# A change to a kernel

A Trainium2 kernel in raw Bass. Each change is traced through the code before it is run; then its result is given, and at the end why.

## The kernel

This version passes the check below. Lines that stand in the diff are not repeated here, as marked.

~~~python
import concourse.bass as bass
from concourse import mybir
from contextlib import ExitStack
P = 128
BATCH, D = 512, 128
TABLES = 26
TILES = BATCH // P
# ... lines 8 to 14 stand in the diff
TABLE_ROWS = 1024
ROW_BLOCKS = TABLE_ROWS // P
TURN = 4
TURNS = -(-N_GATHERED // TURN)
SPAN = FEATURES // 2
PACKED = SPAN + 1
QUADS = 4
SCALAR_QUADS = 2
CHUNKS = 4
GROUPS = P // QUADS // CHUNKS
K_TILES = -(-PACKED // QUADS)
GRAM_ROWS = (QUADS - 1) * SLOTS + FEATURES
A, B = 0, 1
SCALAR_BLOCKS = 1
VECTOR_BLOCKS = ROW_BLOCKS - SCALAR_BLOCKS
STAGE_RING = 3
SPLIT_RING = 2
# ... lines 32 to 39 stand in the diff
def from_b(i, r):
    return i <= r < i + SPAN
def packed_pair(i, r):
    if from_b(i, r):
        return r, i + SPAN
# ... lines 45 to 91 stand in the diff
    ctx = ExitStack()
    with ctx:
        def sb(name, shape, dt):
            return ctx.enter_context(nc.sbuf_tensor(name, shape, dt))
        def psum(name, shape):
            return ctx.enter_context(nc.psum_tensor(name, shape, f32))
# ... lines 98 to 107 stand in the diff
        table_hi = sb("table_hi", [P, SPLIT_RING, ROW_BLOCKS, D], f32r)
        table_lo = sb("table_lo", [P, SPLIT_RING, ROW_BLOCKS, D], f32r)
        ids_bc = sb("ids_bc", [P, 2, BATCH], f16)
        distance = sb("distance", [P, SCALAR_BLOCKS, BATCH], f16)
        minus_row_no = sb("minus_row_no", [P, ROW_BLOCKS], f32)
        onehot = sb("onehot", [P, 2, ROW_BLOCKS, BATCH], f32r)
        eT = sb("eT", [P, BATCH, SLOTS], f32)
        denseT = sb("denseT", [P, TILES, QUADS, P // QUADS], f32)
        pairs = sb("pairs", [P, 2, K_TILES, QUADS, P // QUADS], f32)
        b_mask = sb("b_mask", [P, K_TILES, P // CHUNKS], i32)
        denseT_hi = sb("denseT_hi", [P, TILES, P], f32r)
        denseT_lo = sb("denseT_lo", [P, TILES, P], f32r)
        pairs_hi = sb("pairs_hi", [P, K_TILES, QUADS, P // QUADS], f32r)
        pairs_lo = sb("pairs_lo", [P, K_TILES, QUADS, P // QUADS], f32r)
        wd = sb("wd", [P, H1], f32)
        w1_hi = sb("w1_hi", [P, K_TILES + 1, H1], f32r)
        w1_lo = sb("w1_lo", [P, K_TILES + 1, H1], f32r)
        w2_sb = sb("w2_sb", [P, H1 // P, H2], f32)
        w3_bc = sb("w3_bc", [P, H2], f32)
        b2_bc = sb("b2_bc", [P, H2], f32)
        b1_sb = sb("b1_sb", [P, H1 // P], f32)
        h1_rows = sb("h1_rows", [P, H1], f32)
        dense_sb = h1_rows[:].rearrange("p (t d) -> p t d", t=TILES)
# ... lines 131 to 154 stand in the diff
        distance_ready = sem("distance_ready")
# ... lines 156 to 162 stand in the diff
        dense_lo_ready = sem("dense_lo_ready")
        gram_filled = sem("gram_filled")
        pairs_scalar = sem("pairs_scalar")
        pairs_vector = sem("pairs_vector")
        pairs_merged = sem("pairs_merged")
        pairs_hi_ready = sem("pairs_hi_ready")
        pairs_lo_ready = sem("pairs_lo_ready")
        h1_filled = sem("h1_filled")
        h1_copied = sem("h1_copied")
        h2_filled = sem("h2_filled")
        h2_read = sem("h2_read")
        y_ready = sem("y_ready")
        block = ctx.enter_context(nc.Block())
        def tile(t):
            return slice(t * P, (t + 1) * P)
        def turned(q):
            return range(q * TURN, min((q + 1) * TURN, N_GATHERED))
        def drain_target(step):
            if step[0] == "dense":
                return eT[:, :, 0]
            if step[0] == "onehot":
                return eT[:, :, 1 + step[1]]
            _, t, q = step
            slot = 1 + N_ONEHOT + q * TURN
            n = len(turned(q))
            return eT[:, tile(t), slot:slot + n].rearrange("p b f -> p f b")
        def drain_source(step):
            bank = ring[RING.index(step) % 2]
            if step[0] == "turn":
                n = len(turned(step[2]))
                return bank[:, 0:n * P].rearrange("p (f b) -> p f b", f=n)
            return bank[:, 0:BATCH]
        def groups(c):
            return slice(c * GROUPS, (c + 1) * GROUPS)
        def pairs_parts(c, s, j):
            n = packed_in(j)
            block = gram[SLOTS * s:SLOTS * s + FEATURES, c % 2, :, s * FEATURES + j:s * FEATURES + j + SPAN + QUADS * (n - 1) + 1]
            src = bass.AP(tensor=block.tensor, offset=block.offset,
                          ap=[block.ap[0], [SPAN, 2], [QUADS, n], [P, GROUPS]])
            return pairs[SLOTS * j:SLOTS * j + FEATURES, :, 0:n, s, groups(c)], src
        def chunk_of(part, c):
            return part[:, :, :, groups(c)]
        def stage_parts(n):
            slot = n % SPLIT_RING
            stage = n % STAGE_RING
            if n < N_ONEHOT:
                return (staged[:, stage].rearrange("p (k d) -> p k d", d=D), table_hi[:, slot], table_lo[:, slot])
            if n == STAGES - 1:
                return wd[:], w1_hi[:, K_TILES], w1_lo[:, K_TILES]
            k = slice((n - N_ONEHOT) * (WIDE // H1), min((n - N_ONEHOT + 1) * (WIDE // H1), K_TILES))
            size = k.stop - k.start
            return (staged[:, stage, 0:size * H1].rearrange("p (k m) -> p k m", m=H1), w1_hi[:, k], w1_lo[:, k])
        def stage_source(n):
            if n < N_ONEHOT:
                return onehot_tables[n]
            if n == STAGES - 1:
                return w1_dense
            at = (n - N_ONEHOT) * WIDE
            return w1_pairs[:, at:min(at + WIDE, K_TILES * H1)]
        def load_stage(queue, n):
            source = stage_source(n)
# ... lines 224 to 245 stand in the diff
            nc.gpsimd.memset(eT[:, :, FEATURES:SLOTS], 0.0).then_inc(cleared, 1)
            pool.wait_ge(ids_landed, 16)
            for t in range(TILES):
                for g, f in enumerate(GATHERED_TABLES):
                    if t >= 2 and g % TURN == 0:
                        pool.wait_ge(ring_filled, RING.index(("turn", t - 2, g // TURN)) + 1)
                    nc.gpsimd.indirect_dma_start(
                        rows[:, t % 2, g, :], None, tables[f],
                        bass.IndirectOffsetOnAxis(ap=ids_sb[:, t, f:f + 1], axis=0),
# ... lines 255 to 260 stand in the diff
                    pe.wait_ge(drained[drained_by(RING[n - 2])], drains(RING[n - 2]))
                return ring[n % 2]
            for step in STEPS:
                kind = step[0]
                if kind == "dense":
                    bank = take_bank(step)
                    pe.wait_ge(dense_landed, 32)
# ... lines 268 to 281 stand in the diff
                    for n, (part, ready) in enumerate(((table_hi, hi_ready), (table_lo, lo_ready))):
                        pe.wait_ge(ready, i + 1)
                        for k in range(ROW_BLOCKS):
                            if n == 0:
                                if k < VECTOR_BLOCKS:
                                    pe.wait_ge(onehot_ready, i * VECTOR_BLOCKS + k + 1)
                                else:
# ... lines 289 to 294 stand in the diff
                    bank = take_bank(step)
                    if q == 0 and t == 0:
                        pe.wait_ge(dense_landed, 32)
                    pe.wait_ge(rows_landed[t][q], 16 * len(turned(q)))
                    for n, g in enumerate(turned(q)):
                        last = nc.tensor.transpose(bank[:, n * P:(n + 1) * P], rows[:, t % 2, g, :], ident[:])
                    last.then_inc(ring_filled, 1)
                elif kind == "gram":
                    _, t, c = step
                    if c == 0:
                        pe.wait_ge(cleared, 2)
                        for who in ("scalar", "vector"):
                            slots = [s for s in RING if s[0] in ("dense", "onehot") or s[:2] == ("turn", t)]
                            pe.wait_ge(drained[who], max(drains(s) for s in slots if drained_by(s) == who))
                    chunk = CHUNKS * t + c
                    if chunk >= 2:
                        pe.wait_ge(pairs_scalar, chunk - 1)
                        pe.wait_ge(pairs_vector, chunk - 1)
                    for g in range(GROUPS):
                        b = t * P + (c * GROUPS + g) * QUADS
                        last = nc.tensor.matmul(
                            gram[0:GRAM_ROWS, c % 2, g, 0:QUADS * FEATURES],
                            eT[:, b:b + QUADS, :].rearrange("p b f -> p (b f)")[:, 0:GRAM_ROWS],
# ... lines 318 to 365 stand in the diff
                if n == STAGES - 1:
                    act.wait_ge(wd_ready, 1)
                else:
                    act.wait_ge(stage_landed[n % STAGE_RING], 16 * (n // STAGE_RING + 1))
                if SPLIT_RING <= n < N_ONEHOT:
# ... lines 371 to 376 stand in the diff
                    act.dma_start(dense_sb, dense.rearrange("(t p) d -> p t d", p=P)).then_inc(dense_landed, 16)
            for step in STEPS:
# ... lines 379 to 393 stand in the diff
                            act.wait_ge(scalar_onehot_ready, (i - 1) * SCALAR_BLOCKS + n + 1)
                        nc.scalar.activation(distance[:, n, :], ids_bc[:, i % 2, :], ACT.Abs,
                                             bias=minus_row_no[:, k:k + 1]).then_inc(distance_ready, 1)
                    if i >= 2:
                        act.wait_ge(ring_filled, RING.index(("onehot", i - 2)) + 1)
                    for n in range(SCALAR_BLOCKS):
# ... lines 400 to 405 stand in the diff
                    act.wait_ge(ring_filled, RING.index(step) + 1)
                    nc.scalar.activation(
                        denseT[:], drain_source(step).rearrange("p (t g s) -> p t s g", t=TILES, s=QUADS),
                        ACT.Copy).then_inc(dense_copied, 1)
                    nc.scalar.activation(drain_target(step), drain_source(step), ACT.Copy).then_inc(drained["scalar"], 1)
                    act.wait_ge(dense_copied, 1)
                    nc.scalar.activation(denseT_hi[:], denseT[:].rearrange("p t s g -> p t (s g)"),
                                         ACT.Copy).then_inc(dense_copied, 1)
                elif kind in ("onehot", "turn") and drained_by(step) == "scalar":
                    act.wait_ge(ring_filled, RING.index(step) + 1)
                    nc.scalar.activation(drain_target(step), drain_source(step), ACT.Copy).then_inc(drained["scalar"], 1)
                elif kind == "gram":
                    _, t, c = step
                    chunk = CHUNKS * t + c
                    act.wait_ge(gram_filled, chunk + 1)
                    if t >= 1 and c == 0:
                        act.wait_ge(pairs_lo_ready, CHUNKS * t)
                    if chunk == 0:
                        act.wait_ge(cleared, 2)
                    for s in range(SCALAR_QUADS):
                        for j in range(QUADS):
                            to, of = pairs_parts(c, s, j)
                            last = nc.scalar.activation(to, of, ACT.Copy)
                    last.then_inc(pairs_scalar, 1)
                elif kind == "pack":
                    _, t, c = step
                    chunk = CHUNKS * t + c
                    act.wait_ge(pairs_merged, chunk + 1)
                    if t >= 1 and c == 0:
# ... lines 435 to 462 stand in the diff
                    nc.vector.tensor_tensor(wd[:], staged[:, n % STAGE_RING, 0:H1], staged[:, n % STAGE_RING, H1:2 * H1],
                                            ALU.add).then_inc(wd_ready, 1)
                dve.wait_ge(hi_ready, n + 1)
                if SPLIT_RING <= n < N_ONEHOT:
                    dve.wait_ge(ring_filled, RING.index(("onehot", n - SPLIT_RING)) + 1)
                whole, high, low = stage_parts(n)
                nc.vector.tensor_tensor(low, whole, high.bitcast(f32), ALU.subtract).then_inc(lo_ready, 1)
            def pack_low(t, c):
                dve.wait_ge(pairs_hi_ready, CHUNKS * t + c + 1)
                if t >= 1 and c == 0:
                    dve.wait_ge(h1_filled, 2 * t)
                nc.vector.tensor_tensor(chunk_of(pairs_lo, c), chunk_of(pairs[:, A], c), chunk_of(pairs_hi, c).bitcast(f32),
                                        ALU.subtract).then_inc(pairs_lo_ready, 1)
            for step in STEPS:
                kind = step[0]
# ... lines 478 to 486 stand in the diff
                elif kind == "split_w":
                    split_low(N_ONEHOT + step[1])
                    if step[1] == 0:
                        dve.wait_ge(dense_copied, 2)
                        nc.vector.tensor_tensor(denseT_lo[:], denseT[:].rearrange("p t s g -> p t (s g)"),
                                                denseT_hi[:].bitcast(f32), ALU.subtract).then_inc(dense_lo_ready, 1)
                elif kind == "turn" and drained_by(step) == "vector":
                    dve.wait_ge(ring_filled, RING.index(step) + 1)
                    nc.vector.tensor_copy(drain_target(step), drain_source(step)).then_inc(drained["vector"], 1)
                elif kind == "gram":
                    _, t, c = step
                    chunk = CHUNKS * t + c
                    dve.wait_ge(gram_filled, chunk + 1)
                    if t >= 1 and c == 0:
                        dve.wait_ge(pairs_lo_ready, CHUNKS * t)
                    if chunk == 0:
                        dve.wait_ge(cleared, 2)
                    for s in range(SCALAR_QUADS, QUADS):
                        for j in range(QUADS):
                            to, of = pairs_parts(c, s, j)
                            last = nc.vector.tensor_copy(to, of)
                    last.then_inc(pairs_vector, 1)
                elif kind == "pack":
                    _, t, c = step
                    chunk = CHUNKS * t + c
                    if chunk == 0:
                        dve.wait_ge(mask_landed, 16)
                    dve.wait_ge(pairs_scalar, chunk + 1)
                    dve.wait_ge(pairs_vector, chunk + 1)
                    nc.vector.copy_predicated(chunk_of(pairs[:, A], c), b_mask[:].rearrange("p k (s g) -> p k s g", s=QUADS),
                                              chunk_of(pairs[:, B], c)).then_inc(pairs_merged, 1)
                    if c >= 1:
                        pack_low(t, c - 1)
# ... lines 520 to 548 stand in the diff
def layouts(inputs):
    import numpy as np
    def array(name):
        return np.ascontiguousarray(inputs[name])
    w1 = array("W_top1")
    w1_pairs = np.zeros((QUADS, SLOTS, K_TILES, H1), w1.dtype)
    feature = [0] + [1 + f for f in SLOT_TABLE]
    first = {}
    row = D
    for f in range(FEATURES):
        for g in range(f + 1, FEATURES):
            first[f, g] = row
            row += 1
    mask = np.zeros((QUADS, SLOTS, K_TILES), np.int32)
    for i in range(PACKED):
        for r in range(FEATURES):
            at = i % QUADS, r, i // QUADS
            mask[at] = from_b(i, r)
            if packed_pair(i, r):
                w1_pairs[at] = w1[first[tuple(sorted(feature[slot] for slot in packed_pair(i, r)))]]
    onehot_tables = np.zeros((N_ONEHOT, TABLE_ROWS, D), w1.dtype)
    for i, f in enumerate(ONEHOT_TABLES):
        table = array(f"tbl_{f}")
        onehot_tables[i, :len(table)] = table
    ids = array("ids")
    out = {
        "dense": array("r_dense_features"),
        "ids": ids,
        "ids_rows": np.ascontiguousarray(ids.T[list(ONEHOT_TABLES)]),
        "onehot_tables": onehot_tables.reshape(N_ONEHOT, P, WIDE),
        "w1_dense": np.concatenate([w1[:D], w1[row:row + D]], axis=1),
        "w1_pairs": w1_pairs.reshape(P, K_TILES * H1),
        "w2": np.ascontiguousarray(array("W_top2").reshape(H1 // P, P, H2).transpose(1, 0, 2)),
        "w3": array("W_top3").reshape(1, H2),
        "b1": np.ascontiguousarray(array("b_top1").reshape(H1 // P, P).T),
        "b2": array("b_top2").reshape(1, H2),
# ... lines 585 to 591 stand in the diff
    return out
def kernel(**inputs):
    import numpy as np
    import concourse.bacc as bacc
    from concourse.bass_utils import run_bass_kernel_spmd
    nc = bacc.Bacc("TRN2", target_bir_lowering=False, num_devices=1)
    arrays, aps = {}, {}
# ... lines 599 to 606 stand in the diff
~~~

## The check

Each version is built for the chip and then run in the instruction-level simulator with its race detector on. The run must end, and the outputs must be finite and agree with the reference within bounds. A version can fail by a data race, a semaphore race, a deadlock, NaN or inf, wrong values, a read of memory that it has not written, or a refusal by the build. The simulator fills memory that was never written with NaN and refuses most reads of bytes that still belong to an earlier tile.

## Change 1, to the kernel above

~~~diff
--- before.py
+++ after.py
@@ -8,7 +8,7 @@
 FEATURES = TABLES + 1
 SLOTS = 32
 H1, H2 = 512, 256
-ONEHOT_TABLES = (0, 2, 4, 6, 10, 12, 15)
+ONEHOT_TABLES = (0, 2, 4, 6, 10, 12, 15, 16)
 GATHERED_TABLES = tuple(f for f in range(TABLES) if f not in ONEHOT_TABLES)
 SLOT_TABLE = ONEHOT_TABLES + GATHERED_TABLES
 N_ONEHOT, N_GATHERED = len(ONEHOT_TABLES), len(GATHERED_TABLES)
@@ -32,8 +32,9 @@
 WIDE = ROW_BLOCKS * D
 W_STAGES = -(-K_TILES * H1 // WIDE)
 STAGES = N_ONEHOT + W_STAGES + 1
-EARLY_SPLITS = 2
-FIRST_TURN = 1
+FILL = ('T T - - TTLLLL', 'HT HT T T HHTLLLL', 'HT TH T T HHTLLLL', 'H H - - HHLLLHLHHHH')
+LOOKUPS = 'OODOOTTOOTTOOSTSST'
+WARM = 12
 SCALAR_STAGES = 2
 def packed_in(j):
     return len(range(j, PACKED, QUADS))
@@ -45,47 +46,46 @@
     if i < SPAN and r != i + SPAN:
         return r, i
     return None
+LAYER2 = (("turn_h1", 0, 2), ("turn_h1", 2, 2), ("layer2", 0), ("layer2", 2))
+LAST_LAYER2 = (("turn_h1", 0, 2), ("layer2", 0), ("turn_h1", 2, 1), ("turn_h1", 3, 1), ("layer2", 2))
+def h1_turn(t, m):
+    return next(s for s in RING if s[:2] == ("turn_h1", t) and s[2] <= m < s[2] + s[3])
 def schedule():
-    steps = [("ids", 0), ("dense",)]
-    splits = [("split_w", n) for n in range(W_STAGES + 1)]
-    turns = [("turn", 0, q) for q in range(TURNS)]
-    for i in range(N_ONEHOT):
-        if i + 1 < N_ONEHOT:
-            steps.append(("ids", i + 1))
-        steps.append(("onehot", i))
-        if i >= N_ONEHOT - EARLY_SPLITS:
-            steps.append(splits.pop(0))
-        if i >= FIRST_TURN and turns:
-            steps.append(turns.pop(0))
-    while turns or splits:
-        steps += splits[:1] + turns[:1]
-        del splits[:1], turns[:1]
+    later = {
+        "O": [("onehot", i) for i in range(N_ONEHOT)],
+        "D": [("dense",)],
+        "S": [("split_w", n) for n in range(W_STAGES + 1)],
+        "T": [("turn", t, q) for t in range(TILES) for q in range(TURNS)],
+        "L": [("layer1", t, half, part) for t in range(TILES) for half in range(2) for part in ("high", "low")],
+        "H": [(kind, t, *m) for t in range(TILES) for kind, *m in (LAST_LAYER2 if t == TILES - 1 else LAYER2)],
+    }
+    steps = [("ids", 0)]
+    for letter in LOOKUPS:
+        step = later[letter].pop(0)
+        if letter == "O" and later["O"]:
+            steps.append(("ids", step[1] + 1))
+        steps.append(step)
     for t in range(TILES):
-        turns = [("turn", t + 1, q) for q in range(TURNS)] if t + 1 < TILES else []
-        for c in range(CHUNKS):
-            steps.append(("gram", t, c))
-            if t >= 1 and c == 0:
-                steps += [("turn_h1", t - 1, 0), ("turn_h1", t - 1, 1)]
-            if turns:
-                steps.append(turns.pop(0))
-            steps.append(("pack", t, c))
-        if t >= 1:
-            steps.append(("layer2", t - 1))
-        steps += turns
-        steps.append(("layer1", t))
-    steps += [("turn_h1", TILES - 1, 0), ("turn_h1", TILES - 1, 1), ("layer2", TILES - 1), ("turn_y",)]
+        for c, fill in enumerate(FILL[t].split()):
+            if c < CHUNKS:
+                steps.append(("gram", t, c))
+            steps += [later[letter].pop(0) for letter in fill if letter in later]
+            if c < CHUNKS:
+                steps.append(("pack", t, c))
     return steps
 STEPS = schedule()
-RING = [s for s in STEPS if s[0] in ("dense", "onehot", "turn", "turn_h1", "turn_y")]
+RING = [s for s in STEPS if s[0] in ("dense", "onehot", "turn", "turn_h1")]
 def drained_by(step):
-    if step[0] in ("turn", "turn_h1") and step[2] % 2 == 1:
-        return "vector"
+    if step[0] == "turn":
+        return ("scalar", "vector")[step[2] % 2]
+    if step[0] == "turn_h1":
+        return "vector" if step[2] + step[3] == H1 // P else "scalar"
     return "scalar"
 def drains(step):
     upto = RING[: RING.index(step) + 1]
     return sum(drained_by(s) == drained_by(step) for s in upto)
 def dlrm_tower(nc, dense, ids, ids_rows, tables, onehot_tables, w1_dense, w1_pairs, w2, w3, b1, b2,
-               identity, row_numbers, row_pick, packed_from_b, out):
+               identity, row_numbers, packed_from_b, out):
     f32, f32r, f16, i32 = (mybir.dt.float32, mybir.dt.float32r, mybir.dt.float16, mybir.dt.int32)
     ALU = mybir.AluOpType
     ACT = mybir.ActivationFunctionType
@@ -98,10 +98,9 @@
         def sem(name):
             return ctx.enter_context(nc.semaphore(name))
         ids_sb = sb("ids_sb", [P, TILES, TABLES], i32)
-        ids_int = sb("ids_int", [N_ONEHOT, BATCH], i32)
-        ids_half = sb("ids_half", [N_ONEHOT, BATCH], f16)
-        pick = sb("pick", [N_ONEHOT, N_ONEHOT, P], f16)
+        ids_wide = sb("ids_wide", [P, 2, BATCH], i32)
         ident = sb("ident", [P, P], f32)
+        zeros = sb("zeros", [P, 512], f16)
         row_no = sb("row_no", [P, ROW_BLOCKS], f32)
         rows = sb("rows", [P, 2, N_GATHERED, D], f32)
         staged = sb("staged", [P, STAGE_RING, WIDE], f32)
@@ -131,24 +130,23 @@
         h1 = sb("h1", [P, H1 // P, P], f32)
         h2 = sb("h2", [P, 2, H2], f32)
         y_cols = sb("y_cols", [P, TILES], f32)
-        y = sb("y", [TILES, P], f32)
         ring = [psum(f"ring{n}", [P, 512]) for n in range(2)]
         gram = psum("gram", [P, 2, GROUPS, P])
         banks = psum("banks", [P, 2, 512])
         h1_ps = [banks[:, 0, 0:H1 // 2], banks[:, 1, 0:H1 // 2]]
-        h2_ps = banks[:, 1, H1 // 2:H1 // 2 + H2]
+        h2_ps = [banks[:, 0 if t == TILES - 1 else 1, H1 // 2:H1 // 2 + H2] for t in range(TILES)]
         ids_landed = sem("ids_landed")
-        id_rows_landed = sem("id_rows_landed")
+        ids_wide_landed = [sem(f"ids_wide_landed{n}") for n in range(2)]
         row_no_landed = sem("row_no_landed")
-        pick_landed = sem("pick_landed")
         dense_landed = sem("dense_landed")
         stage_landed = [sem(f"stage_landed{n}") for n in range(STAGE_RING)]
         mask_landed = sem("mask_landed")
         mlp_landed = sem("mlp_landed")
         rows_landed = [[sem(f"rows_landed{t}_{q}") for q in range(TURNS)] for t in range(TILES)]
         out_written = sem("out_written")
+        zeros_ready = sem("zeros_ready")
         cleared = sem("cleared")
-        ids_half_ready = sem("ids_half_ready")
+        minus_ready = sem("minus_ready")
         hi_ready = sem("hi_ready")
         lo_ready = sem("lo_ready")
         onehot_ready = sem("onehot_ready")
@@ -156,7 +154,7 @@
         scalar_onehot_ready = sem("scalar_onehot_ready")
         wd_ready = sem("wd_ready")
         ring_filled = sem("ring_filled")
-        ids_filled = sem("ids_filled")
+        blocks_used = sem("blocks_used")
         ids_copied = sem("ids_copied")
         drained = {"scalar": sem("drained_scalar"), "vector": sem("drained_vector")}
         dense_copied = sem("dense_copied")
@@ -224,22 +222,26 @@
             queue.dma_start(staged[:, n % STAGE_RING, 0:source.shape[1]], source).then_inc(stage_landed[n % STAGE_RING], 16)
         @block.sync
         def _(sp):
-            sp.dma_start(ids_int[:], ids_rows).then_inc(id_rows_landed, 16)
+            def load_ids(i):
+                sp.dma_start(ids_wide[:, i % 2], ids_rows[i:i + 1].to_broadcast((P, BATCH))).then_inc(ids_wide_landed[i % 2], 16)
+            load_ids(0)
             sp.dma_start(ids_sb[:], ids.rearrange("(t p) f -> p t f", p=P)).then_inc(ids_landed, 16)
-            sp.dma_start(pick[:], row_pick).then_inc(pick_landed, 16)
-            sp.dma_start(row_no[:], row_numbers).then_inc(row_no_landed, 16)
+            load_ids(1)
             sp.dma_start(ident[:], identity).then_inc(dense_landed, 16)
             for n in range(SCALAR_STAGES, STAGES):
                 if n >= STAGE_RING:
                     sp.wait_ge(lo_ready, n - STAGE_RING + 1)
                 load_stage(sp, n)
+                if n < N_ONEHOT:
+                    sp.wait_ge(ids_copied, n - 1)
+                    load_ids(n)
             sp.dma_start(b_mask[:], packed_from_b).then_inc(mask_landed, 16)
             sp.dma_start(w2_sb[:], w2).then_inc(mlp_landed, 16)
             sp.dma_start(w3_bc[:], w3.to_broadcast((P, H2))).then_inc(mlp_landed, 16)
             sp.dma_start(b1_sb[:], b1).then_inc(mlp_landed, 16)
             sp.dma_start(b2_bc[:], b2.to_broadcast((P, H2))).then_inc(mlp_landed, 16)
-            sp.wait_ge(drained["scalar"], drains(("turn_y",)))
-            sp.dma_start(out, y[:]).then_inc(out_written, 16)
+            sp.wait_ge(y_ready, TILES)
+            sp.dma_start(out, y_cols[:]).then_inc(out_written, 16)
             sp.wait_ge(out_written, 16)
         @block.gpsimd
         def _(pool):
@@ -255,6 +257,9 @@
                     ).then_inc(rows_landed[t][g // TURN], 16)
         @block.tensor
         def _(pe):
+            pe.wait_ge(zeros_ready, 1)
+            for n in range(WARM):
+                nc.tensor.matmul(gram[:, 0, 0:4, :], zeros[:, 0:P], zeros[:], start=True, stop=True)
             def take_bank(step):
                 n = RING.index(step)
                 if n >= 2:
@@ -268,14 +273,6 @@
                     for t in range(TILES):
                         last = nc.tensor.transpose(bank[:, tile(t)], dense_sb[:, t, :], ident[:])
                     last.then_inc(ring_filled, 1)
-                elif kind == "ids":
-                    i = step[1]
-                    if i == 0:
-                        pe.wait_ge(pick_landed, 16)
-                        pe.wait_ge(ids_half_ready, 1)
-                    else:
-                        pe.wait_ge(ids_copied, i)
-                    nc.tensor.matmul(banks[:, 0, :], pick[:, i, :], ids_half[:], start=True, stop=True).then_inc(ids_filled, 1)
                 elif kind == "onehot":
                     i = step[1]
                     bank = take_bank(step)
@@ -289,6 +286,8 @@
                                     pe.wait_ge(scalar_onehot_ready, i * SCALAR_BLOCKS + k - VECTOR_BLOCKS + 1)
                             last = nc.tensor.matmul(bank[:], part[:, i % SPLIT_RING, k, :], onehot[:, i % 2, k, :],
                                                     start=(k == 0 and n == 0), stop=(k == ROW_BLOCKS - 1 and n == 1))
+                            if n == 1 and k < ROW_BLOCKS - 1:
+                                last.then_inc(blocks_used, 1)
                     last.then_inc(ring_filled, 1)
                 elif kind == "turn":
                     _, t, q = step
@@ -318,48 +317,50 @@
                             eT[:, b:b + QUADS, 0:FEATURES], start=True, stop=True)
                     last.then_inc(gram_filled, 1)
                 elif kind == "layer1":
-                    t = step[1]
-                    if t == 0:
-                        pe.wait_ge(lo_ready, STAGES)
-                        pe.wait_ge(dense_lo_ready, 1)
-                        pe.wait_ge(ids_copied, N_ONEHOT)
+                    _, t, half, part = step
+                    m = slice(half * H1 // 2, (half + 1) * H1 // 2)
+                    if part == "high":
+                        if t == 0 and half == 0:
+                            pe.wait_ge(lo_ready, STAGES)
+                        elif t >= 1:
+                            pe.wait_ge(h1_copied, 2 * (t - 1) + half + 1)
+                            if half == 1:
+                                pe.wait_ge(h2_read, t)
+                        z = [denseT_hi[:, t]] + [pairs_hi[:, k].rearrange("p s g -> p (s g)") for k in range(K_TILES)]
+                        w_parts = (w1_hi, w1_lo)
+                        pairs_ready = pairs_hi_ready
                     else:
-                        pe.wait_ge(h1_copied, 2 * t)
-                        pe.wait_ge(h2_read, t)
-                    k_tiles = [(denseT_hi[:, t], denseT_lo[:, t])]
-                    k_tiles += [(pairs_hi[:, k].rearrange("p s g -> p (s g)"), pairs_lo[:, k].rearrange("p s g -> p (s g)"))
-                                for k in range(K_TILES)]
-                    for half in range(2):
-                        m = slice(half * H1 // 2, (half + 1) * H1 // 2)
-                        for n, (high, low) in enumerate(k_tiles):
-                            if half == 0 and n == 1:
-                                pe.wait_ge(pairs_lo_ready, CHUNKS * (t + 1))
-                            k = (n - 1) % (K_TILES + 1)
-                            nc.tensor.matmul(h1_ps[half], high, w1_hi[:, k, m], start=(n == 0), stop=False)
-                            nc.tensor.matmul(h1_ps[half], high, w1_lo[:, k, m], start=False, stop=False)
-                            last = nc.tensor.matmul(h1_ps[half], low, w1_hi[:, k, m], start=False, stop=(n == K_TILES))
+                        if t == 0 and half == 0:
+                            pe.wait_ge(dense_lo_ready, 1)
+                        z = [denseT_lo[:, t]] + [pairs_lo[:, k].rearrange("p s g -> p (s g)") for k in range(K_TILES)]
+                        w_parts = (w1_hi,)
+                        pairs_ready = pairs_lo_ready
+                    for n, z_part in enumerate(z):
+                        if half == 0 and n == 1:
+                            pe.wait_ge(pairs_ready, CHUNKS * (t + 1))
+                        k = (n - 1) % (K_TILES + 1)
+                        for w_part in w_parts:
+                            last = nc.tensor.matmul(h1_ps[half], z_part, w_part[:, k, m],
+                                                    start=(part == "high" and n == 0 and w_part is w1_hi),
+                                                    stop=(part == "low" and n == K_TILES))
+                    if part == "low":
                         last.then_inc(h1_filled, 1)
                 elif kind == "turn_h1":
-                    _, t, half = step
+                    _, t, m, n = step
                     bank = take_bank(step)
-                    pe.wait_ge(h1_copied, 2 * t + half + 1)
-                    for m in range(2):
-                        last = nc.tensor.transpose(bank[:, tile(m)], h1_rows[:, tile(2 * half + m)], ident[:])
+                    pe.wait_ge(h1_copied, 2 * t + m // 2 + 1)
+                    for k in range(n):
+                        last = nc.tensor.transpose(bank[:, tile(k)], h1_rows[:, tile(m + k)], ident[:])
                     last.then_inc(ring_filled, 1)
                 elif kind == "layer2":
-                    t = step[1]
-                    if t == 0:
+                    _, t, m = step
+                    if t == 0 and m == 0:
                         pe.wait_ge(mlp_landed, 64)
-                    for k in range(H1 // P):
-                        if k % 2 == 0:
-                            h1_turn = ("turn_h1", t, k // 2)
-                            pe.wait_ge(drained[drained_by(h1_turn)], drains(h1_turn))
-                        last = nc.tensor.matmul(h2_ps, h1[:, k, :], w2_sb[:, k, :], start=(k == 0), stop=(k == H1 // P - 1))
-                    last.then_inc(h2_filled, 1)
-                elif kind == "turn_y":
-                    bank = take_bank(step)
-                    pe.wait_ge(y_ready, TILES)
-                    nc.tensor.transpose(bank[0:TILES, 0:P], y_cols[:], ident[:]).then_inc(ring_filled, 1)
+                    for k in (m, m + 1):
+                        pe.wait_ge(drained[drained_by(h1_turn(t, k))], drains(h1_turn(t, k)))
+                        last = nc.tensor.matmul(h2_ps[t], h1[:, k, :], w2_sb[:, k, :], start=(k == 0), stop=(k == H1 // P - 1))
+                    if m > 0:
+                        last.then_inc(h2_filled, 1)
         @block.scalar
         def _(act):
             def split_high(n):
@@ -371,6 +372,13 @@
                     act.wait_ge(ring_filled, RING.index(("onehot", n - SPLIT_RING)) + 1)
                 whole, high, _ = stage_parts(n)
                 nc.scalar.activation(high, whole, ACT.Copy).then_inc(hi_ready, 1)
+            def copy_ids(i):
+                act.wait_ge(ids_wide_landed[i % 2], 16 * (i // 2 + 1))
+                if i >= 2:
+                    act.wait_ge(onehot_ready, (i - 1) * VECTOR_BLOCKS)
+                    act.wait_ge(distance_ready, (i - 1) * SCALAR_BLOCKS)
+                nc.scalar.activation(ids_bc[:, i % 2, :], ids_wide[:, i % 2, :], ACT.Copy).then_inc(ids_copied, 1)
+            act.dma_start(row_no[:], row_numbers).then_inc(row_no_landed, 16)
             for n in range(SCALAR_STAGES):
                 load_stage(act, n)
                 if n == 0:
@@ -379,15 +387,12 @@
                 kind = step[0]
                 if kind == "ids":
                     i = step[1]
-                    act.wait_ge(ids_filled, i + 1)
-                    if i >= 2:
-                        act.wait_ge(onehot_ready, (i - 1) * VECTOR_BLOCKS)
-                        act.wait_ge(distance_ready, (i - 1) * SCALAR_BLOCKS)
-                    nc.scalar.activation(ids_bc[:, i % 2, :], banks[:, 0, :], ACT.Copy).then_inc(ids_copied, 1)
+                    if i == 0:
+                        copy_ids(0)
                     split_high(i)
                     act.wait_ge(ids_copied, i + 1)
                     if i == 0:
-                        act.wait_ge(ids_half_ready, 2)
+                        act.wait_ge(minus_ready, 1)
                     for n in range(SCALAR_BLOCKS):
                         k = VECTOR_BLOCKS + n
                         if i >= 1:
@@ -400,6 +405,8 @@
                         act.wait_ge(distance_ready, i * SCALAR_BLOCKS + n + 1)
                         nc.scalar.activation(onehot[:, i % 2, VECTOR_BLOCKS + n, :], distance[:, n, :], ACT.Relu,
                                              bias=1.0, scale=-1.0).then_inc(scalar_onehot_ready, 1)
+                    if i + 1 < N_ONEHOT:
+                        copy_ids(i + 1)
                 elif kind == "split_w":
                     split_high(N_ONEHOT + step[1])
                 elif kind == "dense":
@@ -435,28 +442,22 @@
                         act.wait_ge(h1_filled, 2 * t)
                     nc.scalar.activation(chunk_of(pairs_hi, c), chunk_of(pairs[:, A], c), ACT.Copy).then_inc(pairs_hi_ready, 1)
                 elif kind == "turn_h1" and drained_by(step) == "scalar":
-                    _, t, half = step
+                    _, t, m, n = step
                     if t == 0:
                         act.wait_ge(mlp_landed, 64)
                     else:
                         act.wait_ge(h2_filled, t)
                     act.wait_ge(ring_filled, RING.index(step) + 1)
-                    for m in (2 * half, 2 * half + 1):
-                        last = nc.scalar.activation(h1[:, m, :], ring[RING.index(step) % 2][:, tile(m % 2)], ACT.Relu,
-                                                    bias=b1_sb[:, m:m + 1])
+                    for k in range(n):
+                        last = nc.scalar.activation(h1[:, m + k, :], ring[RING.index(step) % 2][:, tile(k)], ACT.Relu,
+                                                    bias=b1_sb[:, m + k:m + k + 1])
                     last.then_inc(drained["scalar"], 1)
-                elif kind == "turn_y":
-                    act.wait_ge(ring_filled, RING.index(step) + 1)
-                    nc.scalar.activation(y[:].rearrange("t (g s) -> t s g", s=QUADS),
-                                         ring[RING.index(step) % 2][0:TILES, 0:P].rearrange("t (s g) -> t s g", s=QUADS),
-                                         ACT.Copy).then_inc(drained["scalar"], 1)
         @block.vector
         def _(dve):
+            nc.vector.memset(zeros[:], 0.0).then_inc(zeros_ready, 1)
             nc.vector.memset(pairs[:], 0.0).then_inc(cleared, 1)
-            dve.wait_ge(id_rows_landed, 16)
-            nc.vector.tensor_copy(ids_half[:], ids_int[:]).then_inc(ids_half_ready, 1)
             dve.wait_ge(row_no_landed, 16)
-            nc.vector.tensor_scalar(minus_row_no[:], row_no[:], -1.0, None, ALU.mult).then_inc(ids_half_ready, 1)
+            nc.vector.tensor_scalar(minus_row_no[:], row_no[:], -1.0, None, ALU.mult).then_inc(minus_ready, 1)
             def split_low(n):
                 if n == STAGES - 1:
                     dve.wait_ge(stage_landed[n % STAGE_RING], 16 * (n // STAGE_RING + 1))
@@ -478,9 +479,9 @@
                 if kind == "ids":
                     i = step[1]
                     dve.wait_ge(ids_copied, i + 1)
-                    if i >= 2:
-                        dve.wait_ge(ring_filled, RING.index(("onehot", i - 2)) + 1)
                     for k in range(VECTOR_BLOCKS):
+                        if i >= 2:
+                            dve.wait_ge(blocks_used, (i - 2) * (ROW_BLOCKS - 1) + k + 1)
                         nc.vector.tensor_scalar(onehot[:, i % 2, k, :], ids_bc[:, i % 2, :], row_no[:, k:k + 1], None,
                                                 ALU.is_equal).then_inc(onehot_ready, 1)
                     split_low(i)
@@ -520,29 +521,30 @@
                     if c == CHUNKS - 1:
                         pack_low(t, c)
                 elif kind == "layer1":
-                    t = step[1]
-                    for half in range(2):
-                        dve.wait_ge(h1_filled, 2 * t + half + 1)
-                        if t >= 1:
-                            dve.wait_ge(ring_filled, RING.index(("turn_h1", t - 1, half)) + 1)
-                        nc.vector.tensor_copy(h1_rows[:, half * H1 // 2:(half + 1) * H1 // 2], h1_ps[half]).then_inc(h1_copied, 1)
+                    _, t, half, part = step
+                    if part == "high":
+                        continue
+                    dve.wait_ge(h1_filled, 2 * t + half + 1)
+                    if t >= 1:
+                        dve.wait_ge(ring_filled, RING.index(h1_turn(t - 1, 2 * half + 1)) + 1)
+                    nc.vector.tensor_copy(h1_rows[:, half * H1 // 2:(half + 1) * H1 // 2], h1_ps[half]).then_inc(h1_copied, 1)
                 elif kind == "turn_h1" and drained_by(step) == "vector":
-                    _, t, half = step
+                    _, t, m, n = step
                     if t == 0:
                         dve.wait_ge(mlp_landed, 64)
                     else:
                         dve.wait_ge(h2_filled, t)
                     dve.wait_ge(ring_filled, RING.index(step) + 1)
-                    for m in (2 * half, 2 * half + 1):
-                        last = nc.vector.tensor_scalar(h1[:, m, :], ring[RING.index(step) % 2][:, tile(m % 2)],
-                                                       b1_sb[:, m:m + 1], 0.0, ALU.add, ALU.max)
+                    for k in range(n):
+                        last = nc.vector.tensor_scalar(h1[:, m + k, :], ring[RING.index(step) % 2][:, tile(k)],
+                                                       b1_sb[:, m + k:m + k + 1], 0.0, ALU.add, ALU.max)
                     last.then_inc(drained["vector"], 1)
-                elif kind == "layer2":
+                elif kind == "layer2" and step[2] > 0:
                     t = step[1]
                     dve.wait_ge(h2_filled, t + 1)
                     if t >= 1:
                         dve.wait_ge(y_ready, t)
-                    nc.vector.tensor_tensor(h2[:, 0, :], h2_ps, b2_bc[:], ALU.add).then_inc(h2_read, 1)
+                    nc.vector.tensor_tensor(h2[:, 0, :], h2_ps[t], b2_bc[:], ALU.add).then_inc(h2_read, 1)
                     dve.wait_ge(h2_read, t + 1)
                     nc.vector.scalar_tensor_tensor(h2[:, 1, :], h2[:, 0, :], 0.0, w3_bc[:], ALU.max, ALU.mult,
                                                    accum_out=y_cols[:, t:t + 1]).then_inc(y_ready, 1)
@@ -585,7 +587,6 @@
         "identity": np.eye(P, dtype=np.float32),
         "row_numbers": np.arange(TABLE_ROWS, dtype=np.float32).reshape(P, ROW_BLOCKS),
         "packed_from_b": np.repeat(mask.reshape(P, K_TILES, 1), P // CHUNKS, axis=2),
-        "row_pick": np.repeat(np.eye(N_ONEHOT, dtype=np.float16)[:, :, None], P, axis=2),
     }
     for f in GATHERED_TABLES:
         out[f"tbl_{f}"] = array(f"tbl_{f}")
@@ -599,8 +600,9 @@
     for name, a in layouts(inputs).items():
         arrays[f"in_{name}"] = a
         aps[name] = nc.dram_tensor(f"in_{name}", a.shape, mybir.dt.from_np(a.dtype), kind="ExternalInput").ap()
-    out = nc.dram_tensor("out", (TILES, P), mybir.dt.float32, kind="ExternalOutput").ap()
+    out = nc.dram_tensor("out", (P, TILES), mybir.dt.float32, kind="ExternalOutput").ap()
     tables = {f: aps.pop(f"tbl_{f}") for f in GATHERED_TABLES}
     dlrm_tower(nc, tables=tables, out=out, **aps)
     result = run_bass_kernel_spmd(nc, [arrays], core_ids=[0])
-    return result.results[0]["out"].reshape(BATCH, 1)
+    y = result.results[0]["out"].reshape(QUADS, P // QUADS, TILES)
+    return y.transpose(2, 1, 0).reshape(BATCH, 1)
~~~

### Trace

1. The hunks in order:
- `ONEHOT_TABLES` gains 16: N_ONEHOT 8, N_GATHERED 18, TURNS 5, STAGES 8+2+1 = 11.
- `FILL`, `LOOKUPS`, `WARM` replace the two old constants, and `schedule()`, `RING`, `drained_by` and `h1_turn` are rebuilt.
- SBUF: `ids_int`, `ids_half`, `pick`, `y` go; `ids_wide` and `zeros` come. `h2_ps` is a list, with bank 0 for t=3.
- Semaphores: `ids_wide_landed[2]`, `zeros_ready`, `minus_ready`, `blocks_used`.
- SP: `load_ids` is added, `row_no` leaves, and the output comes from `y_cols`.
- PE: warm-up matmuls, no ids matmul, `blocks_used`, layer1 in four parts, turn_h1 in pieces, layer2 in two parts.
- ACT: `copy_ids`. DVE: zeros memset and new waits. The host reorders y.

2. Do the letters exhaust each list? `LOOKUPS` has 8 O, 1 D, 3 S, 6 T. T in FILL is 4, 5, 5, 0, which makes 20 = 4·5. L is 4·4 = 16. H is 0, 4, 4, 9 = 17 = 3·4+5. The sixth T is ("turn",1,0), and FILL[0] supplies q=1..4 before gram(1,0). FILL[1] and FILL[2] supply all of t=2 and t=3. Every list empties exactly.

3. Space. Per partition the change removes 2048+1024+1792+512 bytes and 1024 from `rows`, and adds 4096+1024. The net is a shrink.

4. Warm-up. `gram` is [P,2,8,128] fp32, so `gram[:, 0, 0:4, :]` is 512 columns, exactly one 2 KiB bank. The f16 operands are 128 and 512 columns wide. An output rank differing from the moving rank already occurs in the gram matmul. `zeros` is filled by DVE and awaited through `zeros_ready`. Later gram matmuls are on PE with `start=True`, and the Trainium skill's TensorE page says matmuls complete in program order. No reader touches gram before `gram_filled`.

5. ids_wide slots. For SP n=2: load stage 2, wait `ids_copied` ≥ 1, `load_ids(2)` into slot 0, whose only reader was copy 0. For n=7: wait ≥ 6, so copy 5 has left slot 1. ACT waits 16·(i//2+1) on a semaphore per slot, and one DMA is in flight on each, so partial increments do not mix. i=7 waits 64 on slot 1, for ids 1, 3, 5, 7.

6. ids_bc slots. `copy_ids(j)` waits `onehot_ready` ≥ (j-1)·7 and `distance_ready` ≥ j-1. For j=2 that is 7 and 1, all readers of copy 0. For j=7 it is 42 and 6, readers of copy 5. The int32 SBUF input to an ACT Copy is converted in fp32, and ids below 1024 are exact in f16.

7. onehot slots. PE raises `blocks_used` on the low pass for k=0..6, seven per table, after both reads of block k. DVE at i=2 waits 1..7, at i=7 waits 35+k+1. Block 7 is the scalar one, guarded by `ring_filled`. The last matmul carries only `ring_filled`.

8. Can this head deadlock? ACT in ids1 runs `copy_ids(2)` before draining onehot0. It needs 7 from DVE ids0 and the SP load, which needs only copy 0. ACT ids2 then needs ring_filled 1, and PE onehot0 needs hi/lo 1 and blocks of ids0, all issued. SP at n=5 waits `lo_ready` 3, from DVE ids2, which needs only `blocks_used` 7. `copy_ids(5)`, at the end of ACT ids4, needs onehot_ready 28 from DVE ids3, which needs PE onehot1. Dependencies go backwards in the schedule, so no cycle forms. At the end, SP n=10 waits `lo_ready` 8, produced by ids7.

9. row_no and minus. ACT issues the row_no DMA; DVE waits 16 before reading, and ACT waits `minus_ready` 1 before `minus_row_no`.

10. Did the moved `dense_lo_ready` uncover `denseT_hi`? layer1(0,0,high) now waits only `lo_ready` 11 before reading it. DVE waits `dense_copied` 2 in split_w 0 after lo_ready 9; increments 10 and 11 follow that wait. So 11 implies both denseT_hi and w1_hi, the latter through DVE's `hi_ready` waits. The low part waits `dense_lo_ready` itself. Closed.

11. Pairs. High waits `pairs_hi_ready` 4(t+1), low waits `pairs_lo_ready` 4(t+1), each at half 0, n=1; half 1 follows on PE. ACT and DVE overwrite for t≥1 only after `h1_filled` 2t, raised by the last low matmul of t-1. k is 4,0,1,2,3 in both parts; start is set once, on the high dense w1_hi matmul, and stop on the final low one.

12. Banks. Half 0 writes bank 0, half 1 writes bank 1. By the Trainium skill's PSUM page, start clears bits for the whole bank in the written quadrants, and an overlap between engines collides by bank and quadrant. For t≥1, half 0 waits `h1_copied` 2t-1 and half 1 waits 2t plus `h2_read` t. For t<3, layer2(t,0) writes bank 1; does it collide with the half 1 copy? Its own wait is on h1_turn(t,0), but PE first passed turn_h1(t,2,2), which waits `h1_copied` 2t+2. No collision.

13. The t=3 tail on PE: L(0,high), L(0,low), L(1,high), turn_h1(3,0,2), L(1,low), layer2(3,0), turn_h1(3,2,1), turn_h1(3,3,1), layer2(3,2). turn_h1(3,0,2) waits `h1_copied` 7, so bank 0 has been read before layer2(3,0) opens a group there. Meanwhile DVE may copy bank 1. The bank 1 group is interrupted only by ring-bank transposes, and so is the bank 0 group. DVE issues copy 7, copy 8, turn (3,3,1), layer2, with no wait on a later own step.

14. Drains. (0,2) and (2,1) go to ACT, (2,2) and (3,1) to DVE; both handlers use k from 0 with h1[m+k], matching tile(k) in the transpose. take_bank for turn_h1(3,3,1) waits the scalar drain of (3,0,2). h1 reuse waits `h2_filled` t, incremented once per t at m=2. h1_rows reuse uses h1_turn(t-1,1) and (t-1,3), the last reader of each half. DVE still passes `mlp_landed` 64 in turn_h1(0,2,2) before using b2 and w3.

15. Early turn(1,0): rows slot 1 is landed by its own semaphore, and its eT target is tile 1, unread until gram(1,0), whose waits cover every turn of t=1. Gathers for t≥2 wait for the matching earlier turn.

16. Output. SP waits `y_ready` 4. Row s·32+g, column t goes through reshape(4,32,4).transpose(2,1,0) to t·128+g·4+s, the same order as the removed rearrange. Shape (512,1).

17. Table 16 must have at most 1024 rows for `layouts`; the sizes are not printed, so this remains open.

18. No fault was found. The riskiest new access is layer2(3,0) starting a group in bank 0 while DVE may still be copying h1. It is closed by `pe.wait_ge(h1_copied, 2 * t + m // 2 + 1)` in turn_h1(3,0,2). Next is the early denseT_hi read, closed by the DVE order behind `dense_copied`. The forecast is a pass.

Verdict before the run: it passes the check (chance of passing: 88 in 100).

### Result

The version passed the check.

## Why change 1 passed

A near version failed with a data race:

~~~text
PsumBankConflict: PSUM bank conflict (core 0): PE WRITE(banks) and the earlier DVE READ(banks) both use PSUM bank 7, partitions 0-31, and nothing orders them: the earlier instruction is DVE instruction #252 and engine PE is only synchronized with DVE instructions through #251.
Prior Instruction I-1791 : DVE TensorCopy wait:S[ring_filled]>=34 out=[dt.float32@h1_rows_set+256:[[512, 128], [1, 256]]] in=[dt.float32@banks_set+512:[[1024, 128], [1, 256]]]  update:S[h1_copied]++1
[cut]
~~~

From that version to this one:

~~~diff
--- before.py
+++ after.py
@@ -9,5 +9,5 @@
 SLOTS = 32
 H1, H2 = 512, 256
-ONEHOT_TABLES = (0, 2, 4, 6, 10, 12, 15)
+ONEHOT_TABLES = (0, 2, 4, 6, 10, 12, 15, 16)
 GATHERED_TABLES = tuple(f for f in range(TABLES) if f not in ONEHOT_TABLES)
 SLOT_TABLE = ONEHOT_TABLES + GATHERED_TABLES
@@ -33,6 +33,6 @@
 W_STAGES = -(-K_TILES * H1 // WIDE)
 STAGES = N_ONEHOT + W_STAGES + 1
-FILL = ('TT - TT - TLLLL', 'HT TH T T HHTLLLL', '- HHT - - THHTLLLLTT', 'H H - - HHLLLHLHHHH')
-LOOKUPS = 'OODOOTTOOTTSSOTS'
+FILL = ('T T - - TTLLLL', 'HT HT T T HHTLLLL', 'HT TH T T HHTLLLL', 'H H - - HHLLLHLHHHH')
+LOOKUPS = 'OODOOTTOOTTOOSTSST'
 WARM = 12
 SCALAR_STAGES = 2
@@ -135,5 +135,5 @@
         banks = psum("banks", [P, 2, 512])
         h1_ps = [banks[:, 0, 0:H1 // 2], banks[:, 1, 0:H1 // 2]]
-        h2_ps = banks[:, 1, H1 // 2:H1 // 2 + H2]
+        h2_ps = [banks[:, 0 if t == TILES - 1 else 1, H1 // 2:H1 // 2 + H2] for t in range(TILES)]
         ids_landed = sem("ids_landed")
         ids_wide_landed = [sem(f"ids_wide_landed{n}") for n in range(2)]
@@ -359,5 +359,5 @@
                     for k in (m, m + 1):
                         pe.wait_ge(drained[drained_by(h1_turn(t, k))], drains(h1_turn(t, k)))
-                        last = nc.tensor.matmul(h2_ps, h1[:, k, :], w2_sb[:, k, :], start=(k == 0), stop=(k == H1 // P - 1))
+                        last = nc.tensor.matmul(h2_ps[t], h1[:, k, :], w2_sb[:, k, :], start=(k == 0), stop=(k == H1 // P - 1))
                     if m > 0:
                         last.then_inc(h2_filled, 1)
@@ -545,5 +545,5 @@
                     if t >= 1:
                         dve.wait_ge(y_ready, t)
-                    nc.vector.tensor_tensor(h2[:, 0, :], h2_ps, b2_bc[:], ALU.add).then_inc(h2_read, 1)
+                    nc.vector.tensor_tensor(h2[:, 0, :], h2_ps[t], b2_bc[:], ALU.add).then_inc(h2_read, 1)
                     dve.wait_ge(h2_read, t + 1)
                     nc.vector.scalar_tensor_tensor(h2[:, 1, :], h2[:, 0, :], 0.0, w3_bc[:], ALU.max, ALU.mult,
~~~

The most fragile place is the last tile's tail. `LAST_LAYER2` puts `("layer2", 0)` before the turns of the second half of h1, so PE has waited only for `h1_copied` ≥ 2·3+0+1 = 7. Copy 8, DVE's read of `h1_ps[1]` in bank index 1 of `banks`, may still be running.

`h2_ps = [banks[:, 0 if t == TILES - 1 else 1, ...]]` sends t=3 to bank index 0, whose last reader is copy 7, already awaited. For t<3 `LAYER2` keeps both turns first, so PE has waited for 2t+2 copies before it writes bank index 1.

The near version kept `h2_ps` in bank index 1 for every t. Its message names that DVE copy: input `banks_set+512`, wait `ring_filled` ≥ 34. With 7 one-hot tables the ring holds 1+7+20 = 28 steps besides the h1 turns, and two turns for each of t=0..2 make 34, so this is copy 8. PE was synchronized only through #251, one instruction earlier. The PE write is likely `layer2(3, 0)`, as the message's printed part does not show its instruction.

The deciding rule is in the message and in the Trainium skill's PSUM page: two engines must be ordered by bank and quadrant, even at disjoint columns. The other two differences, the table count and the step strings, do not supply the missing order.

On a chip. No chip run of this version is shown, and a pass in the simulator leaves that open.

The trace in hindsight. The forecast was right. Steps 12 and 13 decided it: `turn_h1(3,0,2)` waits for copy 7, and bank 0 is then free while "DVE may copy bank 1". That is the conflict of the near version, avoided.

One sentence of step 8 is false: DVE ids2 does not need "only `blocks_used` 7" to raise `lo_ready` 3. It also waits for `ids_copied` ≥ 3, and in `split_low(2)` for `hi_ready` ≥ 3 and `ring_filled` ≥ 1. Those come from earlier steps or from ACT's own ids2, so step 8's conclusion is unchanged. 

Step 17's doubt, whether table 16 fits in 1024 rows, is settled for the tested inputs by the pass, since `layouts` would otherwise fail to assign it. Step 8's claim that no cycle forms rests on sampled waits and a general remark; the run ended, which settles it for this build.

To carry over. When a PE step is moved ahead of a wait, list which engine may still read each PSUM bank it writes, by bank and quadrant and not by column. Check that the remaining wait count covers that read, or that the write goes to a bank already released.
